# A change to a kernel

A Trainium2 kernel in raw Bass. Each change is traced through the code before it is run; then its result is given, and at the end why.

## The inputs

From the reference program:

~~~python
kernel_name = 'mk_conv_preact_d2_conv_nchw48_2c24cf'
~~~

The reference program's inputs, by name, type and shape:

~~~text
x: float32 [2, 48, 512, 512]
L0_conv_qkv_w: float32 [144, 48, 1, 1]
L0_conv_dw_w: float32 [144, 1, 3, 3]
L0_conv_proj_w: float32 [48, 48, 1, 1]
L0_conv_temperature: float32 [8, 1, 1]
L1_conv_down_w: float32 [48, 48, 5]
L1_conv_down_b: float32 [48]
L1_conv_right_w: float32 [48, 48, 5]
L1_conv_right_b: float32 [48]
L1_conv_left_w: float32 [48, 48, 5]
L1_conv_left_b: float32 [48]
~~~

## The kernel

This version passes the check below. Parts that the changes do not touch are left out, as marked.

~~~python
from contextlib import ExitStack
import concourse.bass as bass
from concourse import mybir
F32 = mybir.dt.float32
F32R = mybir.dt.float32r
ALU = mybir.AluOpType
ACT = mybir.ActivationFunctionType
AX = mybir.AxisListType
B, C, H, W = 2, 48, 512, 512
HEADS = 8
HC = C // HEADS
N = 4
TOK = W // N
HD = HC * N * N
ODD = 64
PP = ODD + C
T = 16
G = H // T
NP = T // 2
NQ = NP + 1
NB = T // N
W2 = W // 2
# ... lines 23 to 27 left out
def flat(ap):
    return ap.rearrange("p a b -> p (a b)")
def program(nc, x, wqkv, dwqkv, projT, temp, down_w, down_b, right_w, right_b, left_w, left_b,
            gstat, gsel, g112, ident, out):
    def dram(name, shape):
# ... lines 33 to 39 stand in the diff
    l_cols = dram("l_cols", (G, PP, B, H // 2, T))
    with ExitStack() as whole:
        def sem(name):
            return whole.enter_context(nc.semaphore(name))
        def keep(name, shape, dt=F32):
# ... lines 45 to 53 left out
        attT = keep("attT", [HD, B, HEADS, HD])
        x1_stats = keep("x1_stats", [PP, B, G * NP, 6])
        gn1_scale = keep("gn1_scale", [PP, B])
        gn1_bias = keep("gn1_bias", [PP, B])
        g112_sb = keep("g112_sb", [PP, PP])
        eye = keep("eye", [TOK, TOK])
        setup_and_stats(nc, sem, x, wqkv, dwqkv, gstat, gsel, g112, ident, w_high, w_low, g112_sb, eye,
                        gn0_scale, gn0_bias, top_scale, top_bias, end_scale, end_bias)
# ... lines 62 to 68 stand in the diff
        scan(nc, sem, steps_sems, "down", down_w, down_b, x1_scan, d_rows, gn1_scale, gn1_bias)
# ... lines 70 to 76 stand in the diff
    link(nc.vector.tensor_tensor(out, out, root, ALU.add))
    link(nc.vector.tensor_scalar(out, out, 0.5, None, ALU.mult))
    link(nc.vector.reciprocal(out, out))
def setup_and_stats(nc, sem, x, wqkv, dwqkv, gstat, gsel, g112, ident, w_high, w_low, g112_sb, eye,
                    gn0_scale, gn0_bias, top_scale, top_bias, end_scale, end_bias):
    CH, FM = 8192, 512
    BC = 128
    NCH = B * C * H * W // BC // CH
    PER = CH // FM
    xv = x.rearrange("b c h w -> (b c h w)").rearrange("(p n f) -> p n f", p=BC, f=CH)
    with ExitStack() as ctx:
        def sb(name, shape):
            return ctx.enter_context(nc.sbuf_tensor(name, shape, F32))
# ... lines 90 to 102 left out
        cleared, params = sem("cleared"), sem("params")
        chunk = [sem("chunk0"), sem("chunk1")]
        chunk_used = [sem("chunk_used0"), sem("chunk_used1")]
        dv_step = sem("setup_dve")
        mean_ready, group_mean, mv_ready, group_mv = sem("mean_ready"), sem("group_mean"), sem("mv_ready"), sem("group_mv")
        var_ready, root_ready = sem("var_ready"), sem("root_ready")
        NPARAM = 4 + 2 + 6
        with nc.Block() as block:
            @block.sync
            def _(sp):
                sp.dma_start(xs[:, 0], xv[:, 0]).then_inc(chunk[0], 16)
                sp.dma_start(xs[:, 1], xv[:, 1]).then_inc(chunk[1], 16)
                sp.dma_start(gstat_sb[:], gstat).then_inc(params, 16)
                sp.dma_start(gsel_sb[:], gsel).then_inc(params, 16)
                sp.dma_start(g112_sb[:], g112).then_inc(params, 16)
                sp.dma_start(eye[:], ident).then_inc(params, 16)
                sp.wait_ge(cleared, 1)
                for r in range(2):
                    half = slice(ODD * r, ODD * r + C)
                    sp.dma_start(w1[half, :], wqkv).then_inc(params, 16)
                for cfg, r, ty in ((0, 0, 0), (0, 1, 1), (1, 0, 2), (2, 1, 0), (3, 0, 1), (3, 1, 2)):
                    half = slice(ODD * r, ODD * r + C)
                    sp.dma_start(dw[half, cfg], dwqkv[ty].unsqueeze(0).broadcast_to([C, 3, 3 * C])).then_inc(params, 16)
                with sp.Fori(1, NCH // 2) as i:
                    for s in range(2):
                        sp.wait_ge(chunk_used[s], i)
                        sp.dma_start(xs[:, s], xv[:, bass.ds(2 * i + s, 1)]).then_inc(chunk[s], 16)
            @block.vector
            def _(v):
                nc.vector.memset(w1[:], 0.0)
                nc.vector.memset(dw[:], 0.0).then_inc(cleared, 1)
                with v.Fori(0, NCH // 2) as i:
                    for s in range(2):
                        v.wait_ge(chunk[s], 16 * i + 16)
                        for j in range(PER):
                            last = nc.vector.bn_stats(stats[:, bass.ds((2 * i + s) * PER + j, 1), :],
# ... lines 139 to 141 left out
                def link(ins):
                    n[0] += 1
                    ins.then_inc(dv_step, 1)
# ... lines 145 to 151 left out
                nc.vector.tensor_tensor(mv[:, 1:2], mv[:, 1:2], diff[:], ALU.add).then_inc(mv_ready, 1)
                v.wait_ge(group_mv, 1)
                sel = ps_sel[:, 0:2 * B].rearrange("p (b two) -> p b two", two=2)
                nc.vector.tensor_scalar(var[:], sel[:, :, 1], GN_EPS, None, ALU.add).then_inc(var_ready, 1)
# ... lines 156 to 164 left out
                for cfg in range(CFG):
                    for tx in range(3):
                        ins = nc.vector.tensor_tensor(dense[:, cfg, tx], dw[:, cfg, tx], w1[:], ALU.mult)
# ... lines 168 to 171 left out
            def _(act):
                act.wait_ge(var_ready, 1)
                nc.scalar.activation(root[:], var[:], ACT.Sqrt).then_inc(root_ready, 1)
            @block.tensor
            def _(pe):
                pe.wait_ge(params, 16 * NPARAM)
                pe.wait_ge(mean_ready, 1)
                nc.tensor.matmul(ps_mean[:, 0:1], gstat_sb[:], diff[:], start=True, stop=True).then_inc(group_mean, 1)
                pe.wait_ge(mv_ready, 1)
                for b in range(B):
                    last = nc.tensor.matmul(ps_sel[:, 2 * b:2 * b + 2], gsel_sb[:, b], mv[:], start=True, stop=True)
                last.then_inc(group_mv, 1)
def load_pairs(eng, x, b, dst, g, landed, top=False, end=False):
    rows = x[b].rearrange("c (m two) w -> two c m w", two=2)
    a = 1 if top else 0
    e = NQ - 1 if end else NQ
    if top or end:
        eng.dma_start(dst[0:C, a:NQ], rows[1, :, NP * g - 1 + a:NP * g - 1 + NQ]).then_inc(landed, 16)
        eng.dma_start(dst[ODD:PP, 0:e], rows[0, :, NP * g:NP * g + e]).then_inc(landed, 16)
    else:
        eng.dma_start(dst[0:C, :], rows[1, :, bass.ds(NP * g - 1, NQ)]).then_inc(landed, 16)
        eng.dma_start(dst[ODD:PP, :], rows[0, :, bass.ds(NP * g, NQ)]).then_inc(landed, 16)
# ... lines 194 to 200 left out
def attention(nc, sem, x, w_high, w_low, norm0, temp, eye, v_blocks, attT):
    HQ = 2 * HEADS
    QKV = 3 * C
    with ExitStack() as ctx:
        def sb(name, shape, dt=F32):
            return ctx.enter_context(nc.sbuf_tensor(name, shape, dt))
# ... lines 207 to 209 left out
        with ExitStack() as inner:
# ... lines 211 to 225 left out
            tiles_clear, zero_ready, sums_clear = sem("tiles_clear"), sem("zero_ready"), sem("sums_clear")
            def per_batch(name):
                return [sem(f"{name}_b{b}") for b in range(B)]
            raw_in = [[sem(f"qk_raw_in_b{b}_{s}") for s in range(2)] for b in range(B)]
# ... lines 230 to 233 left out
            v_stored = [[sem(f"v_stored_b{b}_{s}") for s in range(2)] for b in range(B)]
# ... lines 235 to 240 left out
            with nc.Block() as block:
                @block.gpsimd
                def _(pool):
                    nc.gpsimd.memset(raw[:], 0.0)
                    nc.gpsimd.memset(x_high[:].bitcast(F32), 0.0)
                    nc.gpsimd.memset(x_low[:].bitcast(F32), 0.0).then_inc(tiles_clear, 1)
                @block.sync
                def _(sp):
                    sp.wait_ge(tiles_clear, 1)
                    for b in range(B):
                        for s in range(2):
                            if b:
                                sp.wait_ge(low_ready[b - 1], G - 1 + s)
                            load_pairs(sp, x, b, raw[:, s], s, raw_in[b][s], top=s == 0)
                        with sp.Fori(1, G // 2 - 1) as i:
                            for s in range(2):
                                sp.wait_ge(low_ready[b], 2 * i + s - 1)
                                load_pairs(sp, x, b, raw[:, s], 2 * i + s, raw_in[b][s])
                        for s in range(2):
                            sp.wait_ge(low_ready[b], G - 3 + s)
                            load_pairs(sp, x, b, raw[:, s], G - 2 + s, raw_in[b][s], end=s == 1)
                @block.scalar
                def _(act):
                    def high(b, g, s, q):
                        act.wait_ge(normed[b], NQ * g + q + 1)
                        nc.scalar.copy(x_high[:, s, q, :, 1:TOK + 1],
                                       raw[:, s, q].rearrange("p (j m) -> p m j", m=N)).then_inc(high_ready[b], 1)
                    def v_block(b, n, g, i):
# ... lines 269 to 272 left out
                        nc.scalar.copy(v_out[:, half, :, i % 2, :], vt_ps[:]).then_inc(vt_moved[b], 1)
# ... lines 274 to 278 left out
                    def group(b, g, s, first, last_group=False):
                        for i in range(NB):
                            n = NB * g + i
                            for dy in (0, 2):
                                if not last_group:
                                    slot = 2 * i + dy // 2 - 1
                                    if slot == 0 and not first:
                                        act.wait_ge(conv_done[b], N * NB * g)
# ... lines 287 to 292 left out
                                act.wait_ge(conv_done[b], N * n + dy + 1)
                                move(nc.scalar.copy, i % 2, dy).then_inc(act_moved[b], 1)
# ... lines 295 to 297 left out
                    for b in range(B):
                        if b:
                            act.wait_ge(conv_done[b - 1], N * NB * G)
# ... lines 301 to 317 left out
                def _(pe):
# ... lines 319 to 330 left out
                    def group(b, g, s, first):
                        pe.wait_ge(low_ready[b], g + 1)
                        for i in range(NB):
                            n = NB * g + i
                            for dy in range(N):
                                if not (first and i == 0 and dy < 2):
                                    if dy % 2 == 0:
                                        pe.wait_ge(act_moved[b], 2 * n + dy // 2)
                                    else:
                                        pe.wait_ge(dve_moved[b], 2 * n + dy // 2)
# ... lines 341 to 378 left out
                def _(v):
# ... lines 380 to 383 left out
                    def norm(b, g, s, q):
                        scale, bias = norm_factors(norm0, b, g, q)
                        nc.vector.tensor_scalar(raw[:, s, q], raw[:, s, q], scale, bias, ALU.mult, ALU.add).then_inc(normed[b], 1)
                    def low(b, g, s, q):
                        v.wait_ge(high_ready[b], NQ * g + q + 1)
                        ins = nc.vector.tensor_tensor(x_low[:, s, q, :, 1:TOK + 1],
                                                      raw[:, s, q].rearrange("p (j m) -> p m j", m=N),
                                                      x_high[:, s, q, :, 1:TOK + 1], ALU.subtract)
                        if q == NQ - 1:
                            ins.then_inc(low_ready[b], 1)
                    def group(b, g, s, first, last_group=False):
                        for i in range(NB):
# ... lines 396 to 399 left out
                            for dy in (1, 3):
                                slot = 2 * i + dy // 2
                                if not last_group:
                                    if slot == 0:
                                        v.wait_ge(raw_in[b][1 - s], 32 if first else 16 * (g + 1 - (1 - s)) + 32)
                                    for q in pairs_at(slot):
                                        norm(b, g + 1, 1 - s, q)
                                v.wait_ge(conv_done[b], N * n + dy + 1)
                                move(nc.vector.tensor_copy, i % 2, dy).then_inc(dve_moved[b], 1)
# ... lines 409 to 419 left out
                            nc.vector.tensor_tensor(sums, sums, sq[:], ALU.add).then_inc(squared[b], 1)
# ... lines 421 to 436 left out
        softmax(nc, sem, sumsq, ones, gram_sb, temp, eye, attT)
def softmax(nc, sem, sumsq, ones, gram_sb, temp, eye, attT):
    HQ = 2 * HEADS
    with ExitStack() as ctx:
        def sb(name, shape):
            return ctx.enter_context(nc.sbuf_tensor(name, shape, F32))
# ... lines 443 to 452 left out
        params, norms, scaled = sem("att_params"), sem("norms"), sem("diag_ready")
        spread, negmax, exped, probs = sem("spread"), sem("negmax"), sem("exped"), sem("probs")
        turned, turned_moved, step = sem("turned"), sem("turned_moved"), sem("att_step")
        norm2_ready, norm_ready = sem("norm2_ready"), sem("norm_ready")
        with nc.Block() as block:
            @block.sync
            def _(sp):
                sp.dma_start(temp_sb[:], temp.broadcast_to([HD, HEADS])).then_inc(params, 16)
            @block.vector
            def _(v):
                n = [0]
                def link(ins):
                    n[0] += 1
                    ins.then_inc(step, 1)
                    v.wait_ge(step, n[0])
                v.wait_ge(params, 16)
                for b in range(B):
# ... lines 470 to 473 left out
                    rk = rnorm[:, b].rearrange("p (h two) -> p h two", two=2)[:, :, 1]
                    link(nc.vector.tensor_tensor(rk, rk, temp_sb[:], ALU.mult))
                    for h in range(HEADS):
                        ins = nc.vector.tensor_scalar(diag[:, h], eye[0:HD, 0:HD], rnorm[:, b, 2 * h + 1:2 * h + 2], None, ALU.mult)
                    ins.then_inc(scaled, 1)
                    v.wait_ge(spread, b + 1)
                    for h in range(HEADS):
                        ins = nc.vector.tensor_scalar(att[:, h], gram_sb[:, b, h], rnorm[:, b, 2 * h:2 * h + 1], None, ALU.mult)
                    link(ins)
# ... lines 483 to 488 left out
                    for h in range(HEADS):
                        ins = nc.vector.tensor_scalar(prob[:, h], prob[:, h], total[:, h:h + 1], None, ALU.mult)
                    ins.then_inc(probs, 1)
                    v.wait_ge(turned, b + 1)
                    nc.vector.tensor_copy(attT[:, b].rearrange("p (f h) d -> p f (h d)", f=2),
                                          ps[:, :, 0:4 * HD]).then_inc(turned_moved, 1)
            @block.scalar
            def _(act):
                for b in range(B):
                    act.wait_ge(norm2_ready, b + 1)
                    nc.scalar.activation(norm[:], norm2[:], ACT.Sqrt).then_inc(norm_ready, 1)
                    act.wait_ge(negmax, b + 1)
                    for h in range(HEADS):
                        nc.scalar.activation(prob[:, h], att[:, h], ACT.Exp, bias=top[:, h:h + 1],
                                             accum_out=total[:, h:h + 1]).then_inc(exped, 1)
            @block.tensor
            def _(pe):
                for b in range(B):
                    if b:
                        pe.wait_ge(turned_moved, b)
                    for k in range(HQ):
                        last = nc.tensor.matmul(ps[:, 0, k:k + 1], sumsq[:, b, k], ones[:, 0:1], start=True, stop=True)
                    last.then_inc(norms, 1)
                    pe.wait_ge(scaled, b + 1)
                    for half in range(2):
                        last = nc.tensor.matmul(ps[:, half, 0:4 * HD], ones[0:HD, :],
                                                flat(diag[:, 4 * half:4 * half + 4]), start=True, stop=True)
                    last.then_inc(spread, 1)
                    pe.wait_ge(probs, b + 1)
# ... lines 518 to 524 stand in the diff
        def sb(name, shape):
            return ctx.enter_context(nc.sbuf_tensor(f"{name}_b{b}", shape, F32))
        def s_(name):
            return sem(f"{name}_b{b}")
        res = sb("res", [PP, 2, NP, W])
        v_in = sb("v_in", [HD, 2, HEADS, NB, TOK])
        mixed = sb("mixed", [TOK, 2, N * N, ODD])
# ... lines 532 to 538 stand in the diff
        cleared, proj_in = s_("mix_cleared"), s_("proj_in")
# ... lines 540 to 548 stand in the diff
        with nc.Block() as block:
            @block.sync
            def _(sp):
                def load_v(g, s):
                    sp.dma_start(v_in[:, s].rearrange("p h i n -> p h (i n)"),
                                 v_blocks[b, bass.ds(g, 1)].rearrange("g p h n -> (g p) h n")).then_inc(v_landed[s], 16)
                def load_res(g, s):
                    rows = x[b].rearrange("c (m two) w -> two c m w", two=2)
# ... lines 557 to 565 stand in the diff
                    sp.dma_start(projd[ODD * q:ODD * q + C, ODD * q:ODD * q + C], projT).then_inc(proj_in, 16)
                load_res(0, 0)
                load_v(1, 1)
                load_res(1, 1)
                with sp.Fori(1, G // 2) as i:
                    for s in range(2):
                        sp.wait_ge(att_done, NB * (2 * i + s - 1))
                        load_v(2 * i + s, s)
                        sp.wait_ge(summed, NM * (2 * i + s - 1))
                        load_res(2 * i + s, s)
                        store(2 * i + s - 2, s)
                for s in range(2):
# ... lines 578 to 584 stand in the diff
                    for m in ms:
                        if not (first and m < NBANK):
                            pe.wait_ge(summed, NM * g + m - NBANK + 1)
                        nc.tensor.matmul(o_ps[:, m % NBANK], projd[:], flat(turned[:, s, m]),
                                         start=True, stop=True).then_inc(o_done, 1)
                def turn(n, slot, first):
                    pe.wait_ge(taken, n + 1)
                    if not first:
                        pe.wait_ge(turn_moved, n)
                    for m in range(NM):
                        last = nc.tensor.transpose(t_ps[:, m], flat(mixed[:, slot, 2 * m:2 * m + 2])[:, 0:PP], eye[:])
                    last.then_inc(turn_done, 1)
                def group(g, s, first):
                    pe.wait_ge(v_landed[s], 8 * (g - s) + 16)
                    for i in range(NB):
                        n = NB * g + i
                        if not (first and i == 0):
                            pe.wait_ge(taken, n)
                        for h in range(HEADS):
                            last = nc.tensor.matmul(a_ps[:, h // 4, (h % 4) * HD:(h % 4 + 1) * HD], v_in[:, s, h, i, :],
                                                    attT[:, b, h], start=True, stop=True)
                        last.then_inc(att_done, 1)
                        if i:
                            turn(n - 1, (i - 1) % 2, first and i == 1)
                        if not first:
                            if i == 0:
                                pe.wait_ge(turn_moved, n)
                            project(g - 1, 1 - s, (2 * i, 2 * i + 1), isinstance(g, int))
                    turn(NB * g + NB - 1, (NB - 1) % 2, False)
# ... lines 614 to 616 left out
                with pe.Fori(1, G // 2) as i:
                    group(2 * i, 0, False)
                    group(2 * i + 1, 1, False)
                pe.wait_ge(turn_moved, NB * G)
                project(G - 1, 1, range(NM), False)
            @block.scalar
            def _(act):
# ... lines 624 to 637 stand in the diff
                            act.wait_ge(turn_done, n - 1)
                        act.wait_ge(att_done, n + 1)
                        take(0, i % 2)
                        take(1, i % 2).then_inc(taken, 1)
                        if i:
# ... lines 643 to 670 stand in the diff
                    for dx2 in range(2):
                        m = 2 * dy + dx2
                        v.wait_ge(o_done, NM * g + m + 1)
                        for q in range(2):
                            ins = nc.vector.tensor_tensor(
                                scan_t[ODD * q:ODD * q + C, s, dy:T:N, dx2:W2:2],
                                o_ps[ODD * q:ODD * q + C, m % NBANK].rearrange("p (i j) -> p i j", j=TOK),
                                res[ODD * r:ODD * r + C, s, q0:NP:2, 2 * dx2 + q:W:N], ALU.add)
                        ins.then_inc(summed, 1)
                    v.wait_ge(summed, NM * g + 2 * dy + 2)
                    for half in range(2):
                        at = dy + 2 * N * half
                        nc.vector.bn_stats(x1_stats[:, b, bass.ds(NP * g + 2 * dy + half, 1), :],
                                           scan_t[:, s, at:at + N + 1:N, :])
                def group(g, s, first, free):
                    for i in range(NB):
                        if not first:
                            if i == 0:
# ... lines 689 to 695 stand in the diff
                group(2, 0, False, None)
                group(3, 1, False, 16)
                with v.Fori(2, G // 2) as i:
                    group(2 * i, 0, False, 16 * i - 16)
# ... lines 700 to 706 stand in the diff
    with ExitStack() as ctx:
        mean = ctx.enter_context(nc.sbuf_tensor("gn1_mean", [PP, B], F32))
        var = ctx.enter_context(nc.sbuf_tensor("gn1_var", [PP, B], F32))
        mv = ctx.enter_context(nc.sbuf_tensor("gn1_mv", [PP, B, 2], F32))
        off = ctx.enter_context(nc.sbuf_tensor("gn1_off", [PP, B], F32))
        gm = ctx.enter_context(nc.sbuf_tensor("gn1_gm", [PP, B], F32))
        root = ctx.enter_context(nc.sbuf_tensor("gn1_root", [PP, B], F32))
        sum_ready, root_ready = sem("gn1_sum_ready"), sem("gn1_root_ready")
        ps = ctx.enter_context(nc.psum_tensor("gn1_ps", [PP, 2, 512], F32))
        step, mean_ready, group_mean, var_ready, group_var = (
            sem("gn1_step"), sem("gn1_mean_ready"), sem("gn1_group_mean"), sem("gn1_var_ready"), sem("gn1_group_var"))
        with nc.Block() as block:
            @block.vector
            def _(v):
                n = [0]
                def link(ins):
                    n[0] += 1
                    ins.then_inc(step, 1)
                    v.wait_ge(step, n[0])
                for b in range(B):
                    link(nc.vector.bn_aggr(mv[:, b], x1_stats[:, b]))
# ... lines 728 to 732 left out
                nc.vector.tensor_tensor(var[:], mv[:, :, 1], off[:], ALU.add).then_inc(var_ready, 1)
                v.wait_ge(group_var, 1)
                nc.vector.tensor_scalar(var[:], ps[:, 1, 0:B], GN_EPS, None, ALU.add).then_inc(sum_ready, 1)
# ... lines 736 to 738 left out
            @block.scalar
            def _(act):
                act.wait_ge(sum_ready, 1)
                nc.scalar.activation(root[:], var[:], ACT.Sqrt).then_inc(root_ready, 1)
            @block.tensor
            def _(pe):
                pe.wait_ge(mean_ready, 1)
                nc.tensor.matmul(ps[:, 0, 0:B], g112_sb[:], mean[:], start=True, stop=True).then_inc(group_mean, 1)
                pe.wait_ge(var_ready, 1)
                nc.tensor.matmul(ps[:, 1, 0:B], g112_sb[:], var[:], start=True, stop=True).then_inc(group_var, 1)
def scan(nc, sem, steps, way, taps, bias, src, dst, scale1, bias1):
    LP = W2
    RING = 8
    LEAD = 4
    n_params = 2 * K + 2 + (way == "up")
    norm = scale1 is not None
    relaid = way in ("up", "left")
    with ExitStack() as ctx:
        def sb(name, shape, dt=F32):
            return ctx.enter_context(nc.sbuf_tensor(f"{way}_{name}", shape, dt))
        def s_(name):
            return sem(f"{way}_{name}")
        u_in = sb("u_in", [PP, 2, T * B * LP])
        o_t = sb("o_t", [PP, 2, T * B * LP])
# ... lines 763 to 772 left out
        cleared, params, taps_ready = s_("cleared"), s_("params"), s_("taps_ready")
        loaded = [s_("loaded0"), s_("loaded1")]
        stored = [s_("stored0"), s_("stored1")]
        normed = s_("normed") if norm else None
        laid = s_("laid") if relaid else None
        conv_done, low_done, rough_ready, hi_ready, state_done, lo_ready = steps
        before_here = WAYS.index(way)
        convs0, states0 = (W - 1) * before_here, W * before_here
# ... lines 781 to 791 left out
        with nc.Block() as block:
            @block.sync
            def _(sp):
                sp.wait_ge(cleared, 1)
                for r in range(2):
                    sp.dma_start(b_sb[ODD * r:ODD * r + C], bias).then_inc(params, 16)
# ... lines 798 to 805 left out
                def load(g, s, first=False, last=False):
                    if way != "up":
                        at = g * -1 + (G - 1) if way == "left" else g
                        tile = one(src, at).rearrange("g p a b c -> (g p) (a b c)")
                        sp.dma_start(u_in[:, s], tile).then_inc(loaded[s], 16)
                        return
                    rows = u_in[:, s].rearrange("p (t x) -> p t x", t=T)
                    here = one(src, g * -1 + (G - 1)).rearrange("g p t b n -> (g p) t (b n)")
                    before = one(src, G - 1 if last else g * -1 + (G - 2)).rearrange("g p t b n -> (g p) t (b n)")
                    if first:
                        sp.dma_start(rows[:, T - 1:T], here[:, T - 1:T]).then_inc(params, 16)
                        sp.dma_start(rows[:, 1:T - 1], here[:, 0:T - 2]).then_inc(loaded[s], 16)
                    else:
                        sp.dma_start(rows[:, 1:T], here[:, 0:T - 1]).then_inc(loaded[s], 16)
                    sp.dma_start(rows[:, 0:1], before[:, T - 1:T]).then_inc(loaded[s], 16)
# ... lines 821 to 824 left out
                def store(g, s):
                    if relaid:
                        sp.wait_ge(laid, (T // LEAD) * g + T // LEAD)
                    else:
                        for b in range(B):
                            sp.wait_ge(state_done[b], states0 + T * g + T)
                    if way == "up":
                        for b in range(B):
                            tile = o_t[:, s].rearrange("p (b c x) -> p b c x", b=B, c=W // T)[:, b]
                            sp.dma_start(dst[:, :, b, bass.ds(g * -NP + NP * (G - 1), NP)].rearrange("c p h t -> p c (h t)"),
                                         tile).then_inc(stored[s], 16)
                    else:
                        at = g * -1 + (G - 1) if way == "left" else g
                        sp.dma_start(one(dst, at).rearrange("g p a b c -> (g p) (a b c)"), o_t[:, s]).then_inc(stored[s], 16)
# ... lines 839 to 849 left out
                for s in range(2):
                    sp.wait_ge(stored[s], 16 * STORES * (G // 2))
            @block.tensor
            def _(pe):
# ... lines 854 to 878 left out
            def _(v):
# ... lines 880 to 883 left out
                nc.vector.memset(o_t[32:64], 0.0).then_inc(cleared, 1)
# ... lines 885 to 894 left out
                def room(g, s, k):
                    if relaid:
                        if k % LEAD == 0:
                            v.wait_ge(laid, (T // LEAD) * g + k // LEAD - 1)
                    elif k == 0:
                        v.wait_ge(stored[s], 8 * STORES * (g - s))
# ... lines 901 to 904 left out
                def steps(g, start):
                    for k in range(start, 2 * T):
# ... lines 907 to 910 left out
                        for b in range(B):
                            v.wait_ge(conv_done[b], convs0 + T * g + k)
                            nc.vector.scalar_tensor_tensor(rough[:, b, k % 2], ps[:, b, 0:LP], b_sb[:, 0:1],
                                                           line(s, k % T, b), ALU.add, ALU.add).then_inc(rough_ready[b], 1)
                            v.wait_ge(low_done[b], convs0 + T * g + k)
                            v.wait_ge(rough_ready[b], states0 + T * g + k + 1)
                            nc.vector.tensor_tensor(state(s, k, b), ps_low[:, b, 0:LP], rough[:, b, k % 2],
                                                    ALU.add).then_inc(state_done[b], 1)
                steps(0, 1)
                with v.Fori(1, G // 2) as i:
                    steps(2 * i, 0)
            @block.gpsimd
            def _(pool):
                def steps(g):
                    for k in range(2 * T):
                        for b in range(B):
                            pool.wait_ge(hi_ready[b], states0 + T * g + k + 1)
                            pool.wait_ge(state_done[b], states0 + T * g + k + 1)
                            nc.gpsimd.tensor_tensor(lo[:, b, 1:LP + 1], state(k // T, k, b), hi[:, b, k % 2, 1:LP + 1],
                                                    ALU.subtract).then_inc(lo_ready[b], 1)
                pool.wait_ge(cleared, 1)
                with pool.Fori(0, G // 2) as i:
                    steps(2 * i)
            @block.scalar
            def _(act):
# ... lines 936 to 938 left out
                def lay(s, k, j):
                    b, m = j // 4 if way == "up" else j // 2, j % 4 if way == "up" else j % 2
                    at = RING - LEAD - k % RING
                    if way == "left":
                        to = o_t[:, s].rearrange("p (b n t) -> p b n t", b=B, t=T)[:, b, :, T - LEAD - k + 2 * m:T - LEAD - k + 2 * m + 2]
                        return nc.scalar.copy(to, ring[:, at + 2 * m:at + 2 * m + 2, b].rearrange("p t n -> p n t"))
                    r, q = m // 2, m % 2
                    h = (T - LEAD - k) // 2
                    tile = o_t[:, s].rearrange("p (b c h m q) -> p b h c m q", b=B, c=W // T, h=NP, q=2)
                    rows = ring[ODD * q:ODD * q + C, at + r:at + LEAD:2, b]
                    return nc.scalar.copy(tile[ODD * r:ODD * r + C, b, h:h + LEAD // 2, :, :, q],
                                          rows.rearrange("p t (c m) -> p t c m", c=W // T))
                def lay_block(g, s, k, at, of):
                    n_ops = 8 if way == "up" else 4
                    if at == 0 and k == 0 and not (isinstance(g, int) and g < 2):
                        act.wait_ge(stored[s], 8 * STORES * (g - s))
# ... lines 955 to 957 left out
                    for j in range(n_ops * at // of, n_ops * (at + 1) // of):
                        ins = lay(s, k, j)
                    if at == of - 1:
                        ins.then_inc(laid, 1)
                def steps(g, first=False, last=False):
                    for k in range(2 * T):
                        for b in range(B):
                            act.wait_ge(rough_ready[b], states0 + T * g + k + 1)
                            nc.scalar.copy(hi[:, b, k % 2, 1:LP + 1], rough[:, b, k % 2]).then_inc(hi_ready[b], 1)
                            if relaid and not (first and k < LEAD):
# ... lines 968 to 978 left out
                act.wait_ge(cleared, 1)
# ... lines 980 to 984 left out
                steps(0, first=True)
                with act.Fori(1, G // 2 - 1) as i:
                    steps(2 * i)
                steps(G - 2, last=True)
# ... lines 989 to 1040 stand in the diff
    group = np.arange(128) // parts
    same = (group[:, None] == group[None, :]).astype(np.float32) / np.float32(parts)
    chan = np.arange(B * C) // GROUP
    gsel = np.zeros((128, B, PP), np.float32)
    g112 = np.zeros((PP, PP), np.float32)
    own = (chan[:C, None] == chan[None, :C]).astype(np.float32) / np.float32(GROUP)
    for r in range(2):
        for b in range(B):
            gsel[:, b, ODD * r:ODD * r + C] = (group[:, None] == chan[None, b * C:(b + 1) * C]) / np.float32(parts)
        for q in range(2):
            g112[ODD * r:ODD * r + C, ODD * q:ODD * q + C] = own / 2
    return {"gstat": same, "gsel": gsel, "g112": g112, "ident": np.eye(TOK, dtype=np.float32)}
def kernel(**inputs):
# ... lines 1054 to 1059 left out
    arrays = {
# ... lines 1061 to 1064 left out
        "projT": a["L0_conv_proj_w"].reshape(C, C).T,
# ... lines 1066 to 1074 left out
    out = nc.dram_tensor("out", (B, C, H, W), F32, kind="ExternalOutput").ap()
# ... lines 1076 to 1078 left out
~~~

## The check

Each version is built for the chip and then run in the instruction-level simulator with its race detector on. The run must end, and the outputs must be finite and agree with the reference within bounds. A version can fail by a data race, a semaphore race, a deadlock, NaN or inf, wrong values, a read of memory that it has not written, or a refusal by the build. The simulator fills memory that was never written with NaN and refuses most reads of bytes that still belong to an earlier tile.

## Change 1, to the kernel above

~~~diff
--- before.py
+++ after.py
@@ -33,7 +33,6 @@
         return nc.dram_tensor(name, shape, F32).ap()
     v_blocks = dram("v_blocks", (B, G, HD, HEADS, NB * TOK))
     x1_scan = dram("x1_scan", (G, PP, T, B, W2))
-    x1_rows = dram("x1_rows", (B, G, PP, NP, W))
     d_rows = dram("d_rows", (G, PP, T, B, W2))
     u_cols = dram("u_cols", (G, PP, B, H // 2, T))
     r_cols = dram("r_cols", (G, PP, T, B, H // 2))
@@ -62,7 +61,7 @@
         norm0 = (gn0_scale, gn0_bias, top_scale, top_bias, end_scale, end_bias)
         attention(nc, sem, x, w_high, w_low, norm0, temp, eye, v_blocks, attT)
         for b in range(B):
-            mix_values(nc, sem, b, x, projT, eye, attT, v_blocks, x1_scan, x1_rows, x1_stats)
+            mix_values(nc, sem, b, x, projT, eye, attT, v_blocks, x1_scan, x1_stats)
         combine_stats(nc, sem, x1_stats, g112_sb, gn1_scale, gn1_bias)
         steps_sems = [[sem(f"{name}{b}") for b in range(B)] for name in ("conv_done", "low_done", "rough_ready", "hi_ready",
                                                                   "state_done", "lo_ready")]
@@ -70,7 +69,7 @@
         scan(nc, sem, steps_sems, "up", down_w, down_b, d_rows, u_cols, None, None)
         scan(nc, sem, steps_sems, "right", right_w, right_b, u_cols, r_cols, None, None)
         scan(nc, sem, steps_sems, "left", left_w, left_b, r_cols, l_cols, None, None)
-        final_sum(nc, sem, x1_rows, l_cols, out)
+        final_sum(nc, sem, x1_scan, l_cols, out)
 def inverse_root(nc, link, out, value, root):
     link(nc.vector.reciprocal(out, root))
     link(nc.vector.tensor_tensor(out, out, value, ALU.mult))
@@ -518,7 +517,7 @@
                     for h in range(HEADS):
                         last = nc.tensor.transpose(ps[:, h // 4, (h % 4) * HD:(h % 4 + 1) * HD], prob[:, h], eye[0:HD, 0:HD])
                     last.then_inc(turned, 1)
-def mix_values(nc, sem, b, x, projT, eye, attT, v_blocks, x1_scan, x1_rows, x1_stats):
+def mix_values(nc, sem, b, x, projT, eye, attT, v_blocks, x1_scan, x1_stats):
     NM = N * N // 2
     NBANK = 4
     with ExitStack() as ctx:
@@ -532,7 +531,6 @@
         turned = sb("turned", [PP, 2, NM, NB, TOK])
         projd = sb("projd", [PP, PP])
         scan_t = sb("scan_t", [PP, 2, T, W2])
-        rows_t = sb("rows_t", [PP, 2, NP, W])
         a_ps = ctx.enter_context(nc.psum_tensor(f"a_ps{b}", [TOK, 2, 512], F32))
         t_ps = ctx.enter_context(nc.psum_tensor(f"t_ps{b}", [PP, NM, TOK], F32))
         o_ps = ctx.enter_context(nc.psum_tensor(f"o_ps{b}", [PP, NBANK, 512], F32))
@@ -540,9 +538,8 @@
         v_landed, res_landed = [s_("v_landed0"), s_("v_landed1")], [s_("res_landed0"), s_("res_landed1")]
         att_done, taken = s_("att_done"), s_("taken")
         turn_done, turn_moved, o_done = s_("turn_done"), s_("turn_moved"), s_("o_done")
-        summed, rows_done = s_("summed"), s_("rows_done")
+        summed = s_("summed")
         scan_out = [s_("scan_out0"), s_("scan_out1")]
-        rows_out = [s_("rows_out0"), s_("rows_out1")]
         def take(half, slot):
             dst = mixed[:, slot, :, 4 * HC * half:4 * HC * (half + 1)].rearrange("p s (h c) -> p h s c", c=HC)
             return nc.scalar.copy(dst, a_ps[:, half, 0:4 * HD].rearrange("p (h s c) -> p h s c", s=N * N, c=HC))
@@ -557,9 +554,8 @@
                     for r in range(2):
                         sp.dma_start(res[ODD * r:ODD * r + C, s], rows[r, :, bass.ds(NP * g, NP)]).then_inc(res_landed[s], 16)
                 def store(g, s):
-                    sp.wait_ge(rows_done, N * g + N)
+                    sp.wait_ge(summed, NM * (g + 1))
                     sp.dma_start(x1_scan[bass.ds(g, 1), :, :, b].rearrange("g p t w -> (g p) t w"), scan_t[:, s]).then_inc(scan_out[s], 16)
-                    sp.dma_start(x1_rows[b, bass.ds(g, 1)].rearrange("g p t w -> (g p) t w"), rows_t[:, s]).then_inc(rows_out[s], 16)
                 load_v(0, 0)
                 sp.wait_ge(cleared, 1)
                 for q in range(2):
@@ -578,7 +574,6 @@
                     store(G - 2 + s, s)
                 for s in range(2):
                     sp.wait_ge(scan_out[s], 16 * (G // 2))
-                    sp.wait_ge(rows_out[s], 16 * (G // 2))
             @block.tensor
             def _(pe):
                 def project(g, s, ms, first):
@@ -624,14 +619,7 @@
                 def turned_out(n, s, i):
                     act.wait_ge(turn_done, n + 1)
                     nc.scalar.copy(turned[:, s, :, i, :], t_ps[:]).then_inc(turn_moved, 1)
-                def rows(g, s, dy):
-                    act.wait_ge(summed, NM * g + 2 * dy + 2)
-                    for q in range(2):
-                        ins = nc.scalar.copy(
-                            rows_t[ODD * (dy % 2):ODD * (dy % 2) + C, s, dy // 2:NP:2, q:W:2],
-                            scan_t[ODD * q:ODD * q + C, s, dy:T:N, :])
-                    ins.then_inc(rows_done, 1)
-                def group(g, s, first, free):
+                def group(g, s, first):
                     for i in range(NB):
                         n = NB * g + i
                         if not (first and i < 2):
@@ -643,28 +631,18 @@
                             if i == 1 and not (isinstance(g, int) and g < 2):
                                 act.wait_ge(o_done, NM * (g - 1))
                             turned_out(n - 1, s, i - 1)
-                        if not first:
-                            if i == 0 and free is not None:
-                                act.wait_ge(rows_out[1 - s], free)
-                            rows(g - 1, 1 - s, i)
                     turned_out(NB * g + NB - 1, s, NB - 1)
                 act.wait_ge(cleared, 1)
-                group(0, 0, True, None)
-                group(1, 1, False, None)
-                group(2, 0, False, None)
-                group(3, 1, False, 16)
-                with act.Fori(2, G // 2) as i:
-                    group(2 * i, 0, False, 16 * i - 16)
-                    group(2 * i + 1, 1, False, 16 * i)
-                act.wait_ge(rows_out[1], 16 * (G // 2 - 1))
-                for dy in range(N):
-                    rows(G - 1, 1, dy)
+                group(0, 0, True)
+                group(1, 1, False)
+                with act.Fori(1, G // 2) as i:
+                    group(2 * i, 0, False)
+                    group(2 * i + 1, 1, False)
             @block.vector
             def _(v):
                 nc.vector.memset(projd[:], 0.0)
                 nc.vector.memset(mixed[:], 0.0)
-                nc.vector.memset(scan_t[:], 0.0)
-                nc.vector.memset(rows_t[:], 0.0).then_inc(cleared, 1)
+                nc.vector.memset(scan_t[:], 0.0).then_inc(cleared, 1)
                 v.wait_ge(cleared, 1)
                 def sums(g, s, dy):
                     r, q0 = dy % 2, dy // 2
@@ -689,7 +667,6 @@
                                 v.wait_ge(res_landed[1 - s], 16 * (g - 1 - (1 - s)) + 32)
                                 if free is not None:
                                     v.wait_ge(scan_out[1 - s], free)
-                                    v.wait_ge(rows_done, N * (g - 2))
                             sums(g - 1, 1 - s, i)
                 group(0, 0, True, None)
                 group(1, 1, False, None)
@@ -700,7 +677,6 @@
                     group(2 * i + 1, 1, False, 16 * i)
                 v.wait_ge(res_landed[1], 16 * G)
                 v.wait_ge(scan_out[1], 16 * (G // 2 - 1))
-                v.wait_ge(rows_done, N * (G - 2))
                 for dy in range(N):
                     sums(G - 1, 1, dy)
 def combine_stats(nc, sem, x1_stats, g112_sb, gn1_scale, gn1_bias):
@@ -989,52 +965,77 @@
                 if relaid:
                     for at in range(2 * LEAD):
                         lay_block(G - 1, 1, T - LEAD, at, 2 * LEAD)
-def final_sum(nc, sem, x1_rows, l_cols, out):
+def final_sum(nc, sem, x1_scan, l_cols, out):
+    D = 4
     with ExitStack() as ctx:
         def sb(name, shape):
             return ctx.enter_context(nc.sbuf_tensor(name, shape, F32))
-        res = sb("fin_res", [PP, 2, NP, W])
-        lt = sb("fin_l", [PP, 2, G, NP, T])
-        o_t = sb("fin_out", [PP, 2, NP, W])
-        landed = [sem("fin_in0"), sem("fin_in1")]
-        added = sem("fin_added")
-        stored = [sem("fin_stored0"), sem("fin_stored1")]
+        xt = sb("fin_x", [PP, 2, T, W2])
+        lt = sb("fin_l", [PP, D, G, NP, T])
+        rows_t = sb("fin_rows", [PP, D, NP, W])
+        x_in, l_in = [sem("fin_x_in0"), sem("fin_x_in1")], [sem(f"fin_l_in{s}") for s in range(D)]
+        gap_clear, laid, added = sem("fin_gap_clear"), sem("fin_laid"), sem("fin_added")
+        stored = [sem(f"fin_stored{s}") for s in range(D)]
         with nc.Block() as block:
             @block.sync
             def _(sp):
-                def load(g, b):
-                    sp.dma_start(res[:, b], x1_rows[b, bass.ds(g, 1)].rearrange("g p h w -> (g p) h w")).then_inc(landed[b], 16)
-                    sp.dma_start(lt[:, b].rearrange("p c h t -> p c (h t)"),
-                                 l_cols[:, :, b, bass.ds(NP * g, NP)].rearrange("c p h t -> p c (h t)")).then_inc(landed[b], 16)
-                for b in range(B):
-                    load(0, b)
-                with sp.Fori(1, G) as g:
-                    for b in range(B):
-                        sp.wait_ge(added, 2 * g - 1 + b)
-                        load(g, b)
+                def load_x(g, b):
+                    sp.dma_start(xt[:, b], x1_scan[bass.ds(g, 1), :, :, b].rearrange("g p t w -> (g p) t w")).then_inc(x_in[b], 16)
+                def load_l(g, b, s):
+                    sp.dma_start(lt[:, s].rearrange("p c h t -> p c (h t)"),
+                                 l_cols[:, :, b, bass.ds(NP * g, NP)].rearrange("c p h t -> p c (h t)")).then_inc(l_in[s], 16)
+                def store(g, b, s):
+                    dst = out[b].rearrange("c (m two) w -> two c m w", two=2)
+                    for r in range(2):
+                        sp.dma_start(dst[r, :, bass.ds(NP * g, NP)], rows_t[ODD * r:ODD * r + C, s]).then_inc(stored[s], 16)
+                def turn(i, s, first):
+                    g, b = 2 * i + s // 2, s % 2
+                    if not (first and s < 2):
+                        sp.wait_ge(laid, 4 * i + s - 1)
+                    load_x(g, b)
+                    if not first:
+                        sp.wait_ge(added, 4 * i + s - 3)
+                    load_l(g, b, s)
+                    if not (first and s < 3):
+                        sp.wait_ge(added, 4 * i + s - 2)
+                        back = 4 + s - 3
+                        store(2 * i - 2 + back // 2, back % 2, back % D)
+                for s in range(D):
+                    turn(0, s, True)
+                with sp.Fori(1, G // 2) as i:
+                    for s in range(D):
+                        turn(i, s, False)
+                for s in range(1, D):
+                    sp.wait_ge(added, 2 * G - D + s + 1)
+                    store(G - 2 + s // 2, s % 2, s)
+                for s in range(D):
+                    sp.wait_ge(stored[s], 16 * G)
+            @block.scalar
+            def _(act):
+                def lay(i, s, first):
+                    act.wait_ge(x_in[s % 2], 32 * i + 16 * (s // 2) + 16)
+                    if not first:
+                        act.wait_ge(stored[s], 32 * i)
+                    for dy in range(N):
+                        for q in range(2):
+                            ins = nc.scalar.copy(rows_t[ODD * (dy % 2):ODD * (dy % 2) + C, s, dy // 2:NP:2, q:W:2],
+                                                 xt[ODD * q:ODD * q + C, s % 2, dy:T:N, :])
+                    ins.then_inc(laid, 1)
+                act.wait_ge(gap_clear, 1)
+                for s in range(D):
+                    lay(0, s, True)
+                with act.Fori(1, G // 2) as i:
+                    for s in range(D):
+                        lay(i, s, False)
             @block.vector
             def _(v):
-                def group(g, first):
-                    for b in range(B):
-                        v.wait_ge(landed[b], 32 * g + 32)
-                        if not first:
-                            v.wait_ge(stored[b], 32 * g)
-                        nc.vector.tensor_tensor(o_t[:, b].rearrange("p h (c t) -> p h c t", t=T),
-                                                res[:, b].rearrange("p h (c t) -> p h c t", t=T),
-                                                lt[:, b].rearrange("p c h t -> p h c t"), ALU.add).then_inc(added, 1)
-                group(0, True)
-                with v.Fori(1, G) as g:
-                    group(g, False)
-            @block.scalar
-            def _(act):
-                with act.Fori(0, G) as g:
-                    for b in range(B):
-                        act.wait_ge(added, 2 * g + b + 1)
-                        dst = out[b].rearrange("c (m two) w -> two c m w", two=2)
-                        for r in range(2):
-                            act.dma_start(dst[r, :, bass.ds(NP * g, NP)], o_t[ODD * r:ODD * r + C, b]).then_inc(stored[b], 16)
-                for b in range(B):
-                    act.wait_ge(stored[b], 32 * G)
+                nc.vector.memset(rows_t[32:64], 0.0).then_inc(gap_clear, 1)
+                with v.Fori(0, G // 2) as i:
+                    for s in range(D):
+                        v.wait_ge(laid, 4 * i + s + 1)
+                        v.wait_ge(l_in[s], 16 * i + 16)
+                        rows = rows_t[:, s].rearrange("p h (c t) -> p h c t", t=T)
+                        nc.vector.tensor_tensor(rows, rows, lt[:, s].rearrange("p c h t -> p h c t"), ALU.add).then_inc(added, 1)
 def constants():
     import numpy as np
     parts = 128 // (B * 16)
~~~

### Trace

1. The hunks in order.
- `program`: DRAM `x1_rows` is removed, and `final_sum` takes `x1_scan`.
- `mix_values`: `rows_t`, `rows_done` and `rows_out` are removed. `store` waits on `summed >= NM*(g+1)`.
- ScalarE in `mix_values`: `rows()` and its waits go, and the loop starts at `Fori(1, G//2)`.
- VectorE in `mix_values`: `cleared` moves to the `scan_t` memset, and two `rows_done` waits go.
- `final_sum` is rewritten with `xt` (2 slots), `lt` and `rows_t` (4 slots), and semaphores `x_in`, `l_in`, `gap_clear`, `laid`, `added`, `stored`.
- Constants: G=32, T=16, NP=8, N=4, NB=4, NM=8, W2=256, D=4.

2. The new store wait in `mix_values`. `summed` rises once per m, so 8 per group, on the q=1 add. At 8(g+1) every add into `scan_t[:, s]` for group g has run on VectorE's in-order queue. In the loop, g=2i+s-2 gives 8(2i+s-1), the value the line above already waits for. The tail waits for 248 and 256, and the final total is 8·32=256. Partitions 48 to 63 of `scan_t` come from the memset, which now carries `cleared`. The `bn_stats` calls after the last add only read `scan_t`, as the store does.

3. The waits that left with `rows()`.
- `rows_done` on VectorE kept the adds from overwriting `scan_t` under ScalarE's read. That reader is gone, and `scan_out[1-s] >= free` still guards against the store.
- Did ScalarE's `summed` wait protect anything else? `turned[:, s]` is guarded by `act.wait_ge(o_done, NM*(g-1))`, `mixed` by `turn_done`, and `a_ps` by `att_done`. `o_ps` is guarded on TensorE by `summed`.
- Groups 2 and 3 now run with a register g, so `isinstance(g, int)` is false and the `o_done` wait is emitted with 8 and 16, the values it had before.
- Did the old chain order the last `bn_stats` of group g before the reuse of `scan_t`? Both are on VectorE, and `rows_done` followed only `summed`, which precedes those `bn_stats`. No ordering is lost there.

4. Is `x1_scan` intact at the end? The "down" scan has it as `src` and writes to `d_rows`, so it holds the same values that fed `x1_rows`. All 112 partitions were stored for each b. The load uses the store's own access pattern, into `xt[:, b]` of shape [112, 16, 256]. Each block ends with waits on its stores.

5. Counting in `final_sum`. Let n=4i+s run from 0 to 63, with g=2i+s//2=n//2 and b=n%2. `laid` and `added` each reach n+1 after item n.
- `xt` slot b: load n waits `laid >= n-1`, meaning item n-2 is laid, and that item was the last reader of the slot. For n=2 the value is 1, for n=63 it is 62.
- ScalarE waits `x_in[s%2] >= 32i+16(s//2)+16`, which is 16(g+1): 16 for n=0 and 1, 32 for n=2, 512 for n=63. Can a later load fill this count early? Load n+2 issues only after `laid >= n+1`, which follows this wait, so one DMA is in flight per semaphore.

6. `lt` slot s. Load n waits `added >= n-3`, so add n-4, the previous reader, is complete. For n=4 the value is 1. VectorE waits `l_in[s] >= 16i+16`. Load n+4 needs `added >= n+1`, so the count cannot be met by the wrong load. The shapes are as before: [112, 32, 128] on both sides.

7. Stores. Turn n waits `added >= n-2`, meaning item n-3 is added, with back=s+1.
- i=0, s=3: back=4, g=0, b=0, slot 0, which is item 0.
- i=1, s=0: back=1, g=0, b=1, slot 1, item 1.
- i=1, s=1: back=2, g=1, b=0, slot 2, item 2.
- i=1, s=2: back=3, g=1, b=1, slot 3, item 3.
- i=15, s=3: g=30, b=0, slot 0, item 60, wait 61.
- Tail: s=1,2,3 wait 62, 63, 64 and store (30,1), (31,0), (31,1), items 61 to 63.

Each slot stores 16 items at 32 each, 512=16·G, matching the final wait.

8. Reuse of `rows_t[:, s]`. Lay n waits `stored[s] >= 32i`, so both DMAs of item n-4 have landed; for n=4 the value is 32. The next store on that slot is item n itself, which needs `added >= n+1`, after this wait. The store of n-4 followed add n-4, so VectorE's access is also finished. The eight copies write disjoint elements, and `laid` rides on the last one of ScalarE's FIFO queue.

9. Is there a cycle? Lay n needs load_x n (turn n) and store n-4 (turn n-1). Turn n needs `laid >= n-1` and `added >= n-2`. Add n-3 needs lay n-3 and load_l n-3, both from earlier turns. Every wait points to a smaller n.

10. The gap partitions. The add covers all 112 partitions of `rows_t[:, s]`, while the copies write 0 to 47 and 64 to 111. `memset(rows_t[32:64], 0.0)` covers 48 to 63 in all four slots. It overlaps the copies on 32 to 47, and `act.wait_ge(gap_clear, 1)` puts it first. The first add waits on `laid`, which follows `gap_clear`, so the same-engine read after write passes through semaphores. For `lt`, partitions 48 to 63 come from `o_t` of the "left" scan, which has `memset(o_t[32:64], 0.0)` and whole-partition copies from `ring`. The lines that fill `ring` are left out. The gap accumulates those values and is never stored, since `store` takes only `ODD*r:ODD*r+C`.

11. Values. In `scan_t`, partition half q holds column parity q, index t is the row, and index w' is column 2w'+q. The copy takes rows dy, dy+4, dy+8, dy+12 into half dy%2 at pairs dy//2, +2, +4, +6. For dy=1, row 5 goes to half 1, pair 2, and 2·2+1=5. For dy=2, row 14 goes to half 0, pair 7. Both sides are [48, 4, 256], and `q:W:2` restores the columns. The store writes half r, pair NP·g+m to row 2m'+r, which agrees.

12. Legality and space. The copies start at partitions 0 or 64, SBUF to SBUF, fp32. The add has both SBUF inputs at partition 0 and writes over `rows` with an identical pattern, element for element. Per partition: `xt` 2·16·256·4=32 KiB, `lt` 4·32·8·16·4=64 KiB, `rows_t` 4·8·512·4=64 KiB, 160 KiB in all. Kept tensors: `attT` 2·8·96·4=6 KiB, `x1_stats` 2·256·6·4=12 KiB, about 1 KiB for `g112_sb` and `eye`. That is about 179 KiB of roughly 208 KiB; the declarations of `w_high` and `w_low` are left out. Semaphores: `mix_values` drops 3 per batch, 6 in all. `final_sum` goes from 5 to 2+4+3+4=13, a net gain of 2. The total against the 256 that the Trainium skill's "Trainium Kernel Development and Optimization" gives cannot be formed from the printed lines.

13. Weighing. No printed line gives a fault. The riskiest new access is ScalarE's rewrite of `rows_t[:, s]` while the previous store may still read it, closed by `act.wait_ge(stored[s], 32 * i)`. Next is the in-place add on the gap partitions, closed by the memset and `gap_clear`. The open points are the SBUF and semaphore totals and the register use of the longer SyncE loop, each a possible build refusal. The forecast is a pass.

Verdict before the run: it passes the check (chance of passing: 85 in 100).

### Result

The version passed the check. It also gave the right result on a Trainium2 chip.

## Why change 1 passed

A near version read memory that it had not written, or went out of bounds:

~~~text
RuntimeError: Attempt to read data for sbuf tensor fin_rows (id: 109) accessed memory that's potentially conflicting with
  - left_o_t (line 734, 
~~~

From that version to this one:

~~~diff
--- before.py
+++ after.py
@@ -975,5 +975,5 @@
         rows_t = sb("fin_rows", [PP, D, NP, W])
         x_in, l_in = [sem("fin_x_in0"), sem("fin_x_in1")], [sem(f"fin_l_in{s}") for s in range(D)]
-        laid, added = sem("fin_laid"), sem("fin_added")
+        gap_clear, laid, added = sem("fin_gap_clear"), sem("fin_laid"), sem("fin_added")
         stored = [sem(f"fin_stored{s}") for s in range(D)]
         with nc.Block() as block:
@@ -1022,4 +1022,5 @@
                                                  xt[ODD * q:ODD * q + C, s % 2, dy:T:N, :])
                     ins.then_inc(laid, 1)
+                act.wait_ge(gap_clear, 1)
                 for s in range(D):
                     lay(0, s, True)
@@ -1029,4 +1030,5 @@
             @block.vector
             def _(v):
+                nc.vector.memset(rows_t[32:64], 0.0).then_inc(gap_clear, 1)
                 with v.Fori(0, G // 2) as i:
                     for s in range(D):
~~~

The weak place is the in-place add in the new `final_sum`. It reads `rows_t[:, s]` on all 112 partitions, while ScalarE's copies write only 0 to 47 and 64 to 111. In the old kernel the add read `res` and `lt`, each filled on all 112 partitions by a DMA, and wrote `o_t`, so no gap was read unwritten.

The deciding rule comes from the check and the message: most reads of bytes that still belong to an earlier tile are refused, and the message shows this one refused. The near version had no memset, and the message names `fin_rows` against `left_o_t`, a tile of the preceding "left" scan. It does not name the reader, but the only other reader of `rows_t` is `store`, so it is the add on partitions 48 to 63: `store` takes only `ODD * r:ODD * r + C`.

`nc.vector.memset(rows_t[32:64], 0.0).then_inc(gap_clear, 1)` writes the gap in all four slots. It also covers 32 to 47, which the copies write, so `act.wait_ge(gap_clear, 1)` puts it first. The add waits on `laid`, which follows that wait. The memset without the wait was not run.

The gap is never stored and VectorE's lanes are independent, so the near version would likely give right outputs on a chip (not run).

The trace in hindsight. The forecast was right. Step 10 decided it: it set the add's 112 partitions against those the copies write, and named the memset and `gap_clear`. No step's conclusion proved false. The last sentence of step 9 is too strong, since lay n waits on load_x n, and add n on lay n and load_l n, all of the same n; within an item the order is load, lay, add, and the other waits point to a smaller n, so there is still no cycle. Step 13 ranked the slot reuse behind `stored[s]` above the gap, whereas the near version broke at the gap. Steps 10 and 12 rested partly on left-out lines: the filling of `ring`, the declarations of `w_high` and `w_low`, and the semaphore total. The pass settles these, together with the register doubt of step 13: the build accepted the kernel and the simulator refused no read of `lt`.

To carry over. When a tile that a DMA filled on all partitions becomes one that engine copies fill in two halves, compare the partitions each reader covers with those written under the new tile's name. A memset over the gap, on another engine in the same Block, that overlaps the copies needs a semaphore or a barrier ahead of them.
